# A change to a kernel

A Trainium2 kernel in Tile for eight cores. Each change is traced through the code before it is run; then its result is given, and at the end why.

## The inputs

From the reference program:

~~~python
kernel_name = 'mk_xattn_ffn_d1_seqx_r8_6848a2'
~~~

The reference program's inputs, by name, type and shape, before any split over the cores:

~~~text
x: bfloat16 [4, 256, 256]
ctx_1024: bfloat16 [4, 256, 128]
L0_xattn_in_proj_w: bfloat16 [256, 128]
L0_xattn_conv_w: bfloat16 [256, 4]
L0_xattn_conv_b: bfloat16 [256]
L0_xattn_x_proj_w: bfloat16 [40, 256]
L0_xattn_dt_proj_w: bfloat16 [256, 8]
L0_xattn_dt_proj_b: bfloat16 [256]
L0_xattn_A_log: bfloat16 [256, 16]
L0_xattn_D: bfloat16 [256]
L0_ffn_w_gate: bfloat16 [256, 8]
L0_ffn_w1: bfloat16 [8, 256, 512]
L0_ffn_w3: bfloat16 [8, 256, 512]
L0_ffn_w2: bfloat16 [8, 512, 256]
~~~

## The kernel

This version passes the check below.

~~~python
from contextlib import ExitStack
import concourse.bass as bass
import concourse.tile as tile
from concourse import mybir
from concourse.replica_groups import get_cc_xor_peer_info
F32 = mybir.dt.float32
BF16 = mybir.dt.bfloat16
ACT = mybir.ActivationFunctionType
ALU = mybir.AluOpType
GROUPS = [list(range(8))]
def input_shard_spec():
    ab = ("core_a", "core_b")
    return {
        "x": (ab, "hbm", None),
        "ctx_1024": (ab, None, None),
        "L0_xattn_dt_proj_w": ("hbm", None),
        "L0_xattn_dt_proj_b": ("hbm",),
        "L0_xattn_A_log": ("hbm", None),
        "L0_xattn_D": ("hbm",),
    }
BDVE = (0, 1)
WARM = (1, 0, 0, 0, 0, 0, 0, 0)
def kernel(tc: tile.TileContext, ins: dict, outs: list) -> None:
    nc = tc.nc
    eng = mybir.EngineType
    with (
        tc.sbuf_pool(name="const", bufs=1) as cp,
        tc.sbuf_pool(name="work", bufs=4) as wp,
        tc.manual_schedule(engines={eng.PE, eng.Activation, eng.DVE, eng.Pool, eng.SP}),
    ):
        with ExitStack() as ctx:
            _body(ctx, tc, nc, ins, outs[0], cp, wp)
def _body(ctx, tc, nc, ins, out, cp, wp):
    ctx_sb = cp.tile([128, 2, 128], BF16, name="ctx_sb")
    win_sb = cp.tile([128, 2, 128], BF16, name="win_sb")
    cw_sb = cp.tile([128, 2, 4], BF16, name="cw_sb")
    cb_sb = cp.tile([128, 2], BF16, name="cb_sb")
    xpw_sb = cp.tile([40, 256], BF16, name="xpw_sb")
    dtw_sb = cp.tile([128, 8], BF16, name="dtw_sb")
    dtb_sb = cp.tile([128, 1], BF16, name="dtb_sb")
    alog_sb = cp.tile([128, 16], BF16, name="alog_sb")
    d_sb = cp.tile([128, 1], BF16, name="d_sb")
    x_sb = cp.tile([128, 256], BF16, name="x_sb")
    wg_sb = cp.tile([128, 2, 8], BF16, name="wg_sb")
    w1_sb = cp.tile([128, 8, 2, 512], BF16, name="w1_sb")
    w3_sb = cp.tile([128, 8, 2, 512], BF16, name="w3_sb")
    w2_sb = cp.tile([128, 8, 4, 256], BF16, name="w2_sb")
    nc.sync.dma_start(out=cw_sb[:], in_=ins["L0_xattn_conv_w"].rearrange("(c p) k -> p c k", p=128))
    nc.sync.dma_start(out=win_sb[:], in_=ins["L0_xattn_in_proj_w"].rearrange("(c p) d -> p c d", p=128))
    nc.sync.dma_start(out=ctx_sb[:], in_=ins["ctx_1024"][0].rearrange("(c p) d -> p c d", p=128))
    nc.sync.dma_start(out=xpw_sb[:], in_=ins["L0_xattn_x_proj_w"][:])
    nc.sync.dma_start(out=dtw_sb[:], in_=ins["L0_xattn_dt_proj_w"][:])
    nc.sync.dma_start(out=x_sb[:], in_=ins["x"][0])
    nc.sync.dma_start(out=cb_sb[:], in_=ins["L0_xattn_conv_b"].rearrange("(c p) -> p c", p=128))
    ident = cp.tile([128, 128], BF16, name="ident")
    nc.gpsimd.memset(ident[:], 0.0)
    nc.gpsimd.affine_select(out=ident[:], in_=ident[:], compare_op=ALU.not_equal, fill=1.0, base=0,
                            pattern=[[-1, 128]], channel_multiplier=1)
    nident = cp.tile([128, 128], BF16, name="nident")
    nc.gpsimd.memset(nident[:], 0.0)
    nc.gpsimd.affine_select(out=nident[:], in_=nident[:], compare_op=ALU.not_equal, fill=-1.0, base=0,
                            pattern=[[-1, 128]], channel_multiplier=1)
    nc.sync.dma_start(out=alog_sb[:], in_=ins["L0_xattn_A_log"][:])
    nc.sync.dma_start(out=dtb_sb[:], in_=ins["L0_xattn_dt_proj_b"].rearrange("(p o) -> p o", o=1))
    nc.sync.dma_start(out=d_sb[:], in_=ins["L0_xattn_D"].rearrange("(p o) -> p o", o=1))
    nc.sync.dma_start(out=wg_sb[:], in_=ins["L0_ffn_w_gate"].rearrange("(k p) e -> p k e", p=128))
    for e in range(8):
        nc.sync.dma_start(out=w1_sb[:, e], in_=ins["L0_ffn_w1"][e].rearrange("(k p) i -> p k i", p=128))
        nc.sync.dma_start(out=w3_sb[:, e], in_=ins["L0_ffn_w3"][e].rearrange("(k p) i -> p k i", p=128))
        nc.sync.dma_start(out=w2_sb[:, e], in_=ins["L0_ffn_w2"][e].rearrange("(k p) i -> p k i", p=128))
    slide = cp.tile([128, 248], BF16, name="slide")
    zz = cp.tile([128, 240], BF16, name="zz")
    nc.vector.memset(zz[:], 0.0)
    nc.vector.memset(slide[:], 0.0)
    mhalf = cp.tile([128, 1], F32, name="mhalf")
    nc.vector.memset(mhalf[:], -0.5)
    eps = cp.tile([128, 1], F32, name="eps")
    nc.vector.memset(eps[:], 1e-5)
    hT = cp.tile([128, 260], BF16, name="hT")
    nc.vector.memset(hT[:, 0:4], 0.0)
    dA_bufs = []
    for i in range(4):
        t = cp.tile([128, 2, 256], F32, name=f"dA{i}")
        nc.vector.memset(t[:, :, 0:1], 0.0)
        dA_bufs.append(t)
    gsel = cp.tile([128, 16], BF16, name="gsel")
    e8m = cp.tile([128, 8], BF16, name="e8m")
    cwf = cp.tile([128, 2, 4], F32, name="cwf")
    recv_x = cp.tile([128, 128], BF16, name="recv_x")
    recv_o = [cp.tile([128, n, 256], BF16, name=f"recv_o{i}") for i, n in enumerate((3, 4))]
    for t in recv_o:
        nc.vector.memset(t[:], 0.0)
    scr = cp.tile([128, 1], F32, name="scr")
    nc.scalar.activation(scr[:], mhalf[:], ACT.Silu)
    sel = cp.tile([128, 16, 16, 8], BF16, name="sel")
    nc.gpsimd.tensor_copy(sel[:], nident[:].rearrange("p (g k) -> p g k", k=8).unsqueeze(2).to_broadcast([128, 16, 16, 8]))
    st0 = cp.tile([128, 6], F32, name="st0")
    mv0 = cp.tile([128, 2], F32, name="mv0")
    rs0 = cp.tile([128, 1], F32, name="rs0")
    ve0 = cp.tile([128, 1], F32, name="ve0")
    nb0 = cp.tile([128, 1], F32, name="nb0")
    sz = cp.tile([128, 256], BF16, name="sz")
    wk = cp.tile([128, 2, 4, 128], BF16, name="wk")
    dg = cp.tile([128, 2, 4, 128], BF16, name="dg")
    u = cp.tile([128, 2, 256], BF16, name="u")
    uo = cp.tile([128, 256], BF16, name="uo")
    xpT = cp.tile([128, 2, 40], BF16, name="xpT")
    dtT = cp.tile([8, 128], BF16, name="dtT")
    m_sb = cp.tile([128, 2, 128], BF16, name="m_sb")
    bw = cp.tile([128, 2, 2, 128], BF16, name="bw")
    am = cp.tile([128, 16, 8], BF16, name="am")
    arep = cp.tile([128, 16], F32, name="arep")
    dd = cp.tile([128, 128], BF16, name="dd")
    dd2 = cp.tile([128, 2, 256], BF16, name="dd2")
    bc = cp.tile([128, 2, 256], BF16, name="bc")
    pt = ctx.enter_context(tc.psum_pool(name="pt", bufs=2))
    def small(shape, dtype, name):
        return pt.tile(shape, dtype, name=name, tag="small")
    with tc.psum_pool(name="pro", bufs=1) as pp:
        ht_ps = pp.tile([128, 512], BF16, name="ht_ps")
        wk0_ps = [pp.tile([128, 256], F32, name=f"wk0_ps{i}") for i in range(2)]
        wk1_ps = pp.tile([128, 512], F32, name="wk1_ps")
        xc_ps = [pp.tile([128, 256], F32, name=f"xc_ps{c}") for c in range(2)]
        hT_ps, tp_ps = ht_ps[:, 0:256], ht_ps[:, 256:512]
        warm_ps = small([128, 512], F32, "warm_ps")
        def warm(n, cols):
            for _ in range(n):
                nc.tensor.matmul(warm_ps[:, 0:cols], lhsT=zz[:, 0:128], rhs=zz[:, 0:cols], start=True, stop=True)
        warm(11, 240)
        warm(3, 64)
        mv_ps = small([128, 2, 256], F32, "mv_ps")
        v_ps = mv_ps[:, 1, :]
        with nc.allow_low_precision(reason="0/1 selector"):
            nc.vector.tensor_reduce(out=slide[:, 120:128], in_=ident[:].rearrange("p (n k) -> p k n", k=8),
                                    axis=mybir.AxisListType.X, op=ALU.add)
            nc.vector.tensor_reduce(out=gsel[:], in_=ident[:].rearrange("p (g k) -> p g k", k=8),
                                    axis=mybir.AxisListType.X, op=ALU.add)
        nc.vector.tensor_copy(e8m[:], slide[:, 120:128])
        for c in range(2):
            nc.vector.tensor_tensor(out=dg[:, c], in0=ident[:].unsqueeze(1).to_broadcast([128, 4, 128]),
                                    in1=cw_sb[:, c, :].unsqueeze(2).to_broadcast([128, 4, 128]), op=ALU.mult)
        for i in range(2):
            nc.tensor.matmul(wk0_ps[i][:], lhsT=win_sb[:, 0, :], rhs=dg[:, 0, 2 * i:2 * i + 2].rearrange("p k e -> p (k e)"), start=True, stop=True)
        for c in range(2):
            nc.tensor.transpose(ht_ps[:, c * 128:(c + 1) * 128], ctx_sb[:, c, :], ident[:])
        nc.scalar.copy(wk[:, 0, 0:2].rearrange("p k e -> p (k e)"), wk0_ps[0][:])
        nc.vector.tensor_copy(wk[:, 0, 2:4].rearrange("p k e -> p (k e)"), wk0_ps[1][:])
        nc.scalar.copy(hT[:, 3:259], hT_ps)
        nc.tensor.matmul(wk1_ps[:], lhsT=win_sb[:, 1, :], rhs=dg[:, 1].rearrange("p k e -> p (k e)"), start=True, stop=True)
        nc.tensor.transpose(ht_ps[0:8, 384:512], dtw_sb[:], ident[:])
        nc.scalar.copy(dtT[:], ht_ps[0:8, 384:512])
        nc.vector.tensor_copy(wk[:, 1].rearrange("p k e -> p (k e)"), wk1_ps[:])
        nc.vector.bn_stats(out=st0[:], in_=x_sb[:])
        nc.vector.bn_aggr(out=mv0[:], in_=st0[:])
        nc.vector.tensor_scalar(out=ve0[:], in0=mv0[:, 1:2], scalar1=1e-5, scalar2=None, op0=ALU.add)
        nc.gpsimd.tensor_tensor(out=rs0[:], in0=ve0[:], in1=mhalf[:], op=ALU.pow)
        pid = nc.vector.partition_id()
        half = nc.vector.snap(pid % 2)
        other = nc.vector.snap(1 - half)
        for c in range(2):
            for k in range(4):
                nc.tensor.matmul(xc_ps[c][:], lhsT=wk[:, c, k, :], rhs=hT[:, k:k + 256], start=(k == 0), stop=(k == 3))
            nc.scalar.activation(u[:, c, :], xc_ps[c][:], ACT.Silu, bias=cb_sb[:, c:c + 1])
        for i in range(2):
            nc.tensor.matmul(mv_ps[:, 0, i * 128:(i + 1) * 128], lhsT=xpw_sb[0:8, i * 128:(i + 1) * 128], rhs=dtT[:], start=True, stop=True)
        nc.vector.tensor_copy(m_sb[:].rearrange("p c e -> p (c e)"), mv_ps[:, 0, :])
        for c in range(2):
            nc.tensor.transpose(ht_ps[:, 256 + c * 40:256 + (c + 1) * 40], xpw_sb[:, c * 128:(c + 1) * 128], ident[0:40, 0:40])
        nc.vector.tensor_copy(xpT[:].rearrange("p c k -> p (c k)"), tp_ps[:, 0:80])
        for c in range(2):
            nc.vector.tensor_scalar(out=bw[:, c, 0].rearrange("p (n k) -> p n k", k=8),
                                    in0=xpT[:, c, 8:24].unsqueeze(2).to_broadcast([128, 16, 8]), scalar1=-1.0, scalar2=None, op0=ALU.mult)
            nc.vector.tensor_copy(bw[:, c, 1].rearrange("p (n k) -> p n k", k=8),
                                  xpT[:, c, 24:40].unsqueeze(2).to_broadcast([128, 16, 8]))
        for c in range(2):
            nc.tensor.matmul(v_ps, lhsT=m_sb[:, c, :], rhs=u[:, c, :], start=(c == 0), stop=(c == 1))
        nc.vector.tensor_copy(uo[:], u[:, bass.ds(half, 1), :])
        nc.scalar.activation(dd2[:, 0, :], v_ps, ACT.Softplus, bias=dtb_sb[:])
        bc_ps = small([128, 2, 256], F32, "bc_ps")
        for t in range(2):
            for c in range(2):
                nc.tensor.matmul(bc_ps[:, t, :], lhsT=bw[:, c, t, :], rhs=u[:, c, :], start=(c == 0), stop=(c == 1))
        nc.vector.tensor_tensor(out=am[:], in0=alog_sb[:].unsqueeze(2).to_broadcast([128, 16, 8]),
                                in1=e8m[:].unsqueeze(1).to_broadcast([128, 16, 8]), op=ALU.mult)
        nc.vector.tensor_copy(bc[:], bc_ps[:])
        a_ps = small([128, 16], F32, "a_ps")
        nc.tensor.matmul(a_ps[:], lhsT=am[:].rearrange("p n k -> p (n k)"), rhs=gsel[:], start=True, stop=True)
        nc.vector.tensor_tensor(out=dd2[:, 1, :], in0=dd2[:, 0, :], in1=uo[:], op=ALU.mult)
        nc.scalar.activation(arep[:], a_ps[:], ACT.Exp)
    with tc.psum_pool(name="pbig", bufs=3) as pbig:
        y_ps = small([128, 256], F32, "y_ps")
        reps, cs_t, pend, done_y = {}, {}, [], 0
        def emit_rep(q):
            reps[q] = [pbig.tile([128, 2, 256], F32, name=f"rep{t}") for t in range(2)]
            for t in range(2):
                for i in range(2):
                    nc.tensor.matmul(reps[q][t][:, i, :], lhsT=sel[:, 2 * q + i].rearrange("p n k -> p (n k)"),
                                     rhs=dd2[:, t, :], start=True, stop=True)
        def emit_y(q):
            for i in range(2):
                g = 2 * q + i
                nc.tensor.matmul(y_ps[:], lhsT=slide[:, 120 - 8 * g:248 - 8 * g], rhs=cs_t[q][:, i, :],
                                 start=False, stop=(g == 15))
        def emit_cmul(q, e, gs=(0, 2)):
            if q not in cs_t:
                cs_t[q] = wp.tile([128, 2, 256], BF16, name="cs", bufs=8)
            n = gs[1] - gs[0]
            e.tensor_tensor(out=cs_t[q][:, gs[0]:gs[1], :], in0=s_ts[q][:, gs[0]:gs[1], :],
                            in1=bc[:, 1, :].unsqueeze(1).to_broadcast([128, n, 256]), op=ALU.mult)
        def warm(n, cols):
            for _ in range(n):
                nc.tensor.matmul(warm_ps[:, 0:cols], lhsT=ident[:], rhs=w1_sb[:, 0, 0, 0:cols], start=True, stop=True)
        emit_rep(0)
        emit_rep(1)
        emit_rep(2)
        du_t, b_ts, s_ts = {}, {}, {}
        def emit_du(q):
            du_t[q] = wp.tile([128, 2, 256], BF16, name="du")
            nc.scalar.copy(du_t[q][:], reps[q][1][:])
        def emit_dA(q):
            for i in range(2):
                g = 2 * q + i
                nc.scalar.activation(dA_bufs[q % 4][:, i, 1:256], reps[q][0][:, i, 1:256], ACT.Exp, scale=arep[:, g:g + 1])
        def emit_b(q):
            b_ts[q] = wp.tile([128, 2, 256], BF16, name="b_t")
            (nc.vector if q in BDVE else nc.gpsimd).tensor_tensor(
                out=b_ts[q][:], in0=reps[q][1][:] if q in BDVE else du_t[q][:], in1=bc[:, 0, :].unsqueeze(1).to_broadcast([128, 2, 256]), op=ALU.mult)
        def emit_scan(q):
            s_ts[q] = wp.tile([128, 2, 256], BF16, name="s", bufs=8)
            nc.vector.tensor_tensor_scan(out=s_ts[q][:].rearrange("p g l -> p (g l)"),
                                         data0=dA_bufs[q % 4][:].rearrange("p g l -> p (g l)"),
                                         data1=b_ts[q][:].rearrange("p g l -> p (g l)"), initial=0.0, op0=ALU.mult, op1=ALU.add)
        emit_b(0)
        emit_b(1)
        emit_dA(0)
        emit_dA(1)
        emit_du(2)
        emit_rep(3)
        emit_du(3)
        warm_ps = small([128, 512], F32, "warm_ps")
        pool_order = {0: (2, 3), 1: (4,), 2: (5,), 3: (6, "C1"), 4: (7, "C2"), 5: ("C3",)}
        dve_c = {1: (0,), 4: (4,), 5: (5,), 6: (6,), 7: (7,)}
        y_order = {2: (0,), 4: (1,), 5: (4,), 6: (2, 5), 7: (3,)}
        for q in range(8):
            if q == 1:
                nc.vector.tensor_tensor(out=dd[:], in0=ident[:], in1=d_sb[:].to_broadcast([128, 128]), op=ALU.mult)
                xp = cp.tile([128, 2, 128], BF16, name="xp")
                for i, h in ((0, half), (1, other)):
                    nc.vector.tensor_copy(xp[:, i, :], x_sb[:, bass.ds(h * 128, 128)])
                nc.vector.tensor_scalar(out=nb0[:], in0=mv0[:, 0:1], scalar1=rs0[:], scalar2=-1.0, op0=ALU.mult, op1=ALU.mult)
                nc.tensor.matmul(y_ps[:], lhsT=dd[:], rhs=uo[:], start=True, stop=False)
            emit_scan(q)
            for it in pool_order.get(q, ()):
                if isinstance(it, str):
                    emit_cmul(int(it[1]), nc.gpsimd, (0, 1) if it == "C3" else (0, 2))
                else:
                    if it not in du_t:
                        if it not in reps:
                            emit_rep(it)
                        emit_du(it)
                    emit_b(it)
            if q + 2 < 8:
                if q + 2 not in reps:
                    emit_rep(q + 2)
                emit_dA(q + 2)
            for p in dve_c.get(q, ()):
                emit_cmul(p, nc.vector)
            if q == 6:
                emit_cmul(3, nc.vector, (1, 2))
            if WARM[q]:
                warm(WARM[q], 512)
            for p in y_order.get(q, ()):
                emit_y(p)
        nc.scalar.activation(sz[:], x_sb[:], ACT.Silu, bias=nb0[:], scale=rs0[:])
        emit_y(6)
        emit_y(7)
    bk = ctx.enter_context(tc.psum_pool(name="bk", bufs=6))
    def bank(shape, name):
        return bk.tile(shape, F32, name=name, tag="bank")
    g_own = cp.tile([128, 128], BF16, name="g_own")
    g_oth = cp.tile([128, 128], BF16, name="g_oth")
    nc.vector.tensor_tensor(out=g_oth[:], in0=y_ps[:, bass.ds(other * 128, 128)], in1=sz[:, bass.ds(other * 128, 128)], op=ALU.mult)
    nc.vector.tensor_tensor(out=g_own[:], in0=y_ps[:, bass.ds(half * 128, 128)], in1=sz[:, bass.ds(half * 128, 128)], op=ALU.mult)
    res = [cp.tile([128, 128], BF16, name=f"res{i}") for i in range(2)]
    with tc.collective(replica_groups=GROUPS, shared_outs=[recv_x[:], recv_o[0][:], recv_o[1][:]], sems=3) as cc:
        sx, *so = cc.sems
        for arm in tc.SwitchCoreId([mybir.EngineType.Pool], n=128):
            peer = get_cc_xor_peer_info(arm.logical, 1)
            cc.remote_dma(recv_x[:], g_oth[:], remote_sem=sx, pid=peer.peer_pid, routing_id=peer.peer_routing_id, dma_engine_mask=peer.peer_dma_mask)
            cc.wait_inc(sx, bin(peer.peer_dma_mask).count("1"), acquire=[recv_x[:]])
        st1 = cp.tile([128, 2, 6], F32, name="st1")
        mv1 = cp.tile([128, 2], F32, name="mv1")
        rs1 = cp.tile([128, 1], F32, name="rs1")
        x2_ps = small([128, 2, 128], F32, "x2_ps")
        warm_ps = bank([128, 512], "warm_ps")
        def warm(n, cols):
            for _ in range(n):
                nc.tensor.matmul(warm_ps[:, 0:cols], lhsT=ident[:], rhs=w1_sb[:, 0, 0, 0:cols], start=True, stop=True)
        nc.tensor.matmul(x2_ps[:, 0, :], lhsT=ident[:], rhs=xp[:, 0, :], start=True, stop=False)
        nc.tensor.matmul(x2_ps[:, 0, :], lhsT=g_own[:], rhs=ident[:], start=False, stop=True)
        nc.vector.bn_stats(out=st1[:, 0, :], in_=x2_ps[:, 0, :])
        nc.tensor.matmul(x2_ps[:, 1, :], lhsT=ident[:], rhs=xp[:, 1, :], start=True, stop=False)
        warm(3, 128)
        nc.tensor.matmul(x2_ps[:, 1, :], lhsT=recv_x[:], rhs=ident[:], start=False, stop=True)
        nc.vector.bn_stats(out=st1[:, 1, :], in_=x2_ps[:, 1, :])
        nc.vector.bn_aggr(out=mv1[:], in_=st1[:])
        nc.scalar.activation(rs1[:], mv1[:, 1:2], ACT.Abs_reciprocal_sqrt, bias=eps[:])
        scr2 = cp.tile([128, 1], F32, name="scr2")
        nc.scalar.activation(scr2[:], mhalf[:], ACT.Silu)
        xn = cp.tile([128, 256], BF16, name="xn")
        nc.vector.tensor_scalar(out=xn[:], in0=x2_ps[:].rearrange("p i e -> p (i e)"), scalar1=mv1[:, 0:1], scalar2=rs1[:], op0=ALU.subtract, op1=ALU.mult)
        warm(12, 128)
        xt_ps = small([128, 2, 128], BF16, "xt_ps")
        xT = cp.tile([128, 2, 128], BF16, name="xT")
        for k in range(2):
            nc.tensor.transpose(xt_ps[:, k, :], xn[:, k * 128:(k + 1) * 128], ident[:])
        warm(4, 128)
        nc.vector.tensor_copy(xT[:, bass.ds(half, 1), :], xt_ps[:, 0, :].unsqueeze(1))
        nc.vector.tensor_copy(xT[:, bass.ds(other, 1), :], xt_ps[:, 1, :].unsqueeze(1))
        x2 = cp.tile([128, 256], F32, name="x2")
        for i, h in ((0, half), (1, other)):
            nc.vector.tensor_copy(x2[:, bass.ds(h * 128, 128)], x2_ps[:, i, :])
        a_t, b_t, hh_t = {}, {}, {}
        acc = [None, None]
        def up(e, js=(0, 1, 2, 3)):
            n = len(js) * 128
            a_t[e, js] = bank([128, n], "a")
            b_t[e, js] = bank([128, n], "b")
            for t, w in ((a_t, w1_sb), (b_t, w3_sb)):
                for i, j in enumerate(js):
                    for k in range(2):
                        nc.tensor.matmul(t[e, js][:, i * 128:(i + 1) * 128], lhsT=w[:, e, k, j * 128:(j + 1) * 128],
                                         rhs=xT[:, k, :], start=(k == 0), stop=(k == 1))
        def act(e, js=(0, 1, 2, 3)):
            n = len(js) * 128
            sa = wp.tile([128, n], BF16, name=f"sa{n}")
            nc.scalar.activation(sa[:], a_t[e, js][:], ACT.Silu)
            hh = cp.tile([128, n], BF16, name=f"hh{e}_{js[0]}")
            nc.vector.tensor_tensor(out=hh[:], in0=b_t[e, js][:], in1=sa[:], op=ALU.mult)
            for i, j in enumerate(js):
                hh_t[e, j] = hh[:, i * 128:(i + 1) * 128]
        def down(e, h, pool=small):
            cols = slice(h * 128, (h + 1) * 128)
            o_ps = bank([128, 128], "o") if pool is bank else small([128, 128], F32, "o_ps")
            for j in range(4):
                nc.tensor.matmul(o_ps[:], lhsT=hh_t[e, j], rhs=w2_sb[:, e, j, cols], start=(j == 0), stop=(j == 3))
            src = x2[:, cols] if e == 0 else acc[h][:]
            acc[h] = res[h] if e == 7 else wp.tile([128, 128], F32, name=f"acc{h}")
            nc.vector.scalar_tensor_tensor(out=acc[h][:], in0=o_ps[:], scalar=wt[:, e:e + 1], in1=src, op0=ALU.mult, op1=ALU.add)
        lg_ps = small([128, 8], F32, "lg_ps")
        for k in range(2):
            nc.tensor.matmul(lg_ps[:], lhsT=xT[:, k, :], rhs=wg_sb[:, k, :], start=(k == 0), stop=(k == 1))
        th = cp.tile([128, 8], F32, name="th")
        nc.scalar.activation(th[:], lg_ps[:], ACT.Tanh, scale=1.0 / 30.0)
        up(0)
        m8 = cp.tile([128, 8], F32, name="m8")
        nc.vector.max(out=m8[:], in_=th[:])
        nm = cp.tile([128, 1], F32, name="nm")
        nc.vector.tensor_scalar(out=nm[:], in0=m8[:, 0:1], scalar1=-15.0, scalar2=None, op0=ALU.mult)
        t2 = cp.tile([128, 8], F32, name="t2")
        nc.scalar.activation(t2[:], th[:], ACT.Tanh, scale=15.0, bias=nm[:])
        act(0)
        den = cp.tile([128, 8], F32, name="den")
        nc.vector.tensor_scalar(out=den[:], in0=t2[:], scalar1=-1.0, scalar2=1.0, op0=ALU.mult, op1=ALU.add)
        nc.vector.reciprocal(out=den[:], in_=den[:])
        pr = cp.tile([128, 8], F32, name="pr")
        psum_ = cp.tile([128, 1], F32, name="psum_")
        nc.vector.scalar_tensor_tensor(out=pr[:], in0=t2[:], scalar=1.0, in1=den[:], op0=ALU.add, op1=ALU.mult, accum_out=psum_[:])
        rp = cp.tile([128, 1], F32, name="rp")
        nc.vector.reciprocal(out=rp[:], in_=psum_[:])
        mk = cp.tile([128, 8], F32, name="mk")
        nc.vector.tensor_scalar(out=mk[:], in0=th[:], scalar1=m8[:, 1:2], scalar2=rp[:], op0=ALU.is_ge, op1=ALU.mult)
        wt = cp.tile([128, 8], F32, name="wt")
        nc.vector.tensor_tensor(out=wt[:], in0=mk[:], in1=pr[:], op=ALU.mult)
        up(1)
        act(1)
        up(2)
        for e in range(2, 7):
            act(e)
            down(e - 2, 0)
            down(e - 2, 1)
            if e < 6:
                up(e + 1)
        up(7, (0, 1))
        up(7, (2, 3))
        act(7, (0, 1))
        down(5, 0)
        down(5, 1)
        act(7, (2, 3))
        down(6, 0, bank)
        down(6, 1, bank)
        down(7, 0)
        down(7, 1, bank)
        for arm in tc.SwitchCoreId([mybir.EngineType.Pool], n=128):
            r = arm.logical % 8
            base = arm.logical - r
            if r:
                to = get_cc_xor_peer_info(arm.logical, r)
                far = int(r >= 4)
                for h in range(2):
                    cc.remote_dma(recv_o[far][:, r - (4 if far else 1), h * 128:(h + 1) * 128], res[h][:], remote_sem=so[far],
                                  pid=to.peer_pid, routing_id=to.peer_routing_id, dma_engine_mask=to.peer_dma_mask)
            else:
                for far, ranks in enumerate((range(1, 4), range(4, 8))):
                    total = sum(bin(get_cc_xor_peer_info(base + i, i).peer_dma_mask).count("1") for i in ranks)
                    cc.wait_inc(so[far], 2 * total, acquire=[recv_o[far][:]])
    ov = out.rearrange("b (h p) d -> p (b h) d", p=128)
    nc.sync.dma_start(out=ov[:, 1:4, :], in_=recv_o[0][:])
    nc.sync.dma_start(out=ov[:, 4:8, :], in_=recv_o[1][:])
    for h in range(2):
        nc.scalar.dma_start(out=ov[:, 0, h * 128:(h + 1) * 128], in_=res[h][:])
~~~

## The check

Each version is built for the chip and then run in the instruction-level simulator with its race detector on. The run must end, and the outputs must be finite and agree with the reference within bounds. A version can fail by a data race, a semaphore race, a deadlock, NaN or inf, wrong values, a read of memory that it has not written, or a refusal by the build. The simulator fills memory that was never written with NaN and refuses most reads of bytes that still belong to an earlier tile. Tile gives a tile its slot at its first write; tiles of one tag take their slots in the order in which the code first writes them, while other ready work may be reordered; a deadlock over slots is found when the kernel is built. The race detector takes semaphore waits and drains, with what follows from them, as order. Queue order serves between TensorE's matmuls and transposes, except in the row-tile case below; on another engine it does not order a compute instruction's write after an earlier compute instruction's read, whatever the distance. It also counts as data races, when nothing orders them, two engines on one PSUM bank and 32-partition quadrant, reads included; two matmuls from different row tiles of one tiling mode into one bank and quadrant; and two Pool instructions in which different Q7 cores both read or both write the same 16 partitions, the cores being counted from each operand's start partition. A wait on an engine's compute instruction covers its earlier compute instructions. Most reads of SBUF or PSUM bytes last written under another tensor's name are refused, padding included.

## Change 1, to the kernel above

~~~diff
--- before.py
+++ after.py
@@ -19,6 +19,7 @@
         "L0_xattn_D": ("hbm",),
     }
 BDVE = (0, 1)
+WPRO = (4, 4)
 WARM = (1, 0, 0, 0, 0, 0, 0, 0)
 def kernel(tc: tile.TileContext, ins: dict, outs: list) -> None:
     nc = tc.nc
@@ -88,8 +89,9 @@
     cwf = cp.tile([128, 2, 4], F32, name="cwf")
     recv_x = cp.tile([128, 128], BF16, name="recv_x")
     recv_o = [cp.tile([128, n, 256], BF16, name=f"recv_o{i}") for i, n in enumerate((3, 4))]
-    for t in recv_o:
-        nc.vector.memset(t[:], 0.0)
+    pid = nc.vector.partition_id()
+    half = nc.vector.snap(pid % 2)
+    other = nc.vector.snap(1 - half)
     scr = cp.tile([128, 1], F32, name="scr")
     nc.scalar.activation(scr[:], mhalf[:], ACT.Silu)
     sel = cp.tile([128, 16, 16, 8], BF16, name="sel")
@@ -123,9 +125,9 @@
         xc_ps = [pp.tile([128, 256], F32, name=f"xc_ps{c}") for c in range(2)]
         hT_ps, tp_ps = ht_ps[:, 0:256], ht_ps[:, 256:512]
         warm_ps = small([128, 512], F32, "warm_ps")
-        def warm(n, cols):
+        def warm(n, cols, dst=None):
             for _ in range(n):
-                nc.tensor.matmul(warm_ps[:, 0:cols], lhsT=zz[:, 0:128], rhs=zz[:, 0:cols], start=True, stop=True)
+                nc.tensor.matmul((dst or warm_ps)[:, 0:cols], lhsT=zz[:, 0:128], rhs=zz[:, 0:cols], start=True, stop=True)
         warm(11, 240)
         warm(3, 64)
         mv_ps = small([128, 2, 256], F32, "mv_ps")
@@ -154,9 +156,8 @@
         nc.vector.bn_aggr(out=mv0[:], in_=st0[:])
         nc.vector.tensor_scalar(out=ve0[:], in0=mv0[:, 1:2], scalar1=1e-5, scalar2=None, op0=ALU.add)
         nc.gpsimd.tensor_tensor(out=rs0[:], in0=ve0[:], in1=mhalf[:], op=ALU.pow)
-        pid = nc.vector.partition_id()
-        half = nc.vector.snap(pid % 2)
-        other = nc.vector.snap(1 - half)
+        for t in recv_o:
+            nc.gpsimd.memset(t[:], 0.0)
         for c in range(2):
             for k in range(4):
                 nc.tensor.matmul(xc_ps[c][:], lhsT=wk[:, c, k, :], rhs=hT[:, k:k + 256], start=(k == 0), stop=(k == 3))
@@ -172,6 +173,7 @@
                                     in0=xpT[:, c, 8:24].unsqueeze(2).to_broadcast([128, 16, 8]), scalar1=-1.0, scalar2=None, op0=ALU.mult)
             nc.vector.tensor_copy(bw[:, c, 1].rearrange("p (n k) -> p n k", k=8),
                                   xpT[:, c, 24:40].unsqueeze(2).to_broadcast([128, 16, 8]))
+        warm(WPRO[0], 128, xc_ps[0])
         for c in range(2):
             nc.tensor.matmul(v_ps, lhsT=m_sb[:, c, :], rhs=u[:, c, :], start=(c == 0), stop=(c == 1))
         nc.vector.tensor_copy(uo[:], u[:, bass.ds(half, 1), :])
@@ -180,19 +182,20 @@
         for t in range(2):
             for c in range(2):
                 nc.tensor.matmul(bc_ps[:, t, :], lhsT=bw[:, c, t, :], rhs=u[:, c, :], start=(c == 0), stop=(c == 1))
+        warm(WPRO[1], 128, xc_ps[0])
         nc.vector.tensor_tensor(out=am[:], in0=alog_sb[:].unsqueeze(2).to_broadcast([128, 16, 8]),
                                 in1=e8m[:].unsqueeze(1).to_broadcast([128, 16, 8]), op=ALU.mult)
+        a_ps = mv_ps[:, 0, 0:16]
+        nc.tensor.matmul(a_ps, lhsT=am[:].rearrange("p n k -> p (n k)"), rhs=gsel[:], start=True, stop=True)
+        nc.vector.tensor_tensor(out=dd2[:, 1, :], in0=dd2[:, 0, :], in1=uo[:], op=ALU.mult)
         nc.vector.tensor_copy(bc[:], bc_ps[:])
-        a_ps = small([128, 16], F32, "a_ps")
-        nc.tensor.matmul(a_ps[:], lhsT=am[:].rearrange("p n k -> p (n k)"), rhs=gsel[:], start=True, stop=True)
-        nc.vector.tensor_tensor(out=dd2[:, 1, :], in0=dd2[:, 0, :], in1=uo[:], op=ALU.mult)
-        nc.scalar.activation(arep[:], a_ps[:], ACT.Exp)
+        nc.scalar.activation(arep[:], a_ps, ACT.Exp)
     with tc.psum_pool(name="pbig", bufs=3) as pbig:
         y_ps = small([128, 256], F32, "y_ps")
         reps, cs_t, pend, done_y = {}, {}, [], 0
-        def emit_rep(q):
+        def emit_rep(q, order=(0, 1)):
             reps[q] = [pbig.tile([128, 2, 256], F32, name=f"rep{t}") for t in range(2)]
-            for t in range(2):
+            for t in order:
                 for i in range(2):
                     nc.tensor.matmul(reps[q][t][:, i, :], lhsT=sel[:, 2 * q + i].rearrange("p n k -> p (n k)"),
                                      rhs=dd2[:, t, :], start=True, stop=True)
@@ -211,8 +214,8 @@
             for _ in range(n):
                 nc.tensor.matmul(warm_ps[:, 0:cols], lhsT=ident[:], rhs=w1_sb[:, 0, 0, 0:cols], start=True, stop=True)
         emit_rep(0)
-        emit_rep(1)
-        emit_rep(2)
+        emit_rep(1, (1, 0))
+        emit_rep(2, (1, 0))
         du_t, b_ts, s_ts = {}, {}, {}
         def emit_du(q):
             du_t[q] = wp.tile([128, 2, 256], BF16, name="du")
~~~

### Trace

1. The hunks in order.
 - `WPRO = (4, 4)` adds two repeat counts.
 - The two `recv_o` memsets leave VectorE, and `pid`, `half`, `other` move up to that place.
 - The first `warm` gains `dst=None` and writes `(dst or warm_ps)[:, 0:cols]`.
 - The memsets of `recv_o` reappear on `nc.gpsimd`, after the `pow` into `rs0`.
 - `warm(WPRO[0], 128, xc_ps[0])` goes before the `v_ps` matmuls, and `warm(WPRO[1], 128, xc_ps[0])` after the `bc_ps` matmuls.
 - `a_ps` stops being a tile of tag `small` and becomes `mv_ps[:, 0, 0:16]`; the `bc` copy moves behind the `dd2[:, 1, :]` product.
 - `emit_rep` gains `order`; calls 1 and 2 use `(1, 0)`.

2. Registers. `half` and `other` are values made by `nc.vector.snap`, first used in `nc.vector.tensor_copy(uo[:], u[:, bass.ds(half, 1), :])`. Later uses are the `xp`, `g_oth`, `g_own`, `xT` and `x2` lines, all on VectorE. The new definition stands before each of them, nothing rewrites `pid`, and the same engine owns them. This closes with the `uo` line.

3. Memsets on Pool. The tiles are [128, 3, 256] and [128, 4, 256] BF16 in SBUF, starting at partition 0, so the operand is legal for GpSimd and each Q7 core writes its own 16 partitions. Neighbours on Pool are the `pow` into `rs0` before and `emit_b(2)` after (the `sel` copy is earlier); they touch other tiles.

4. Could a peer's write reach `recv_o` on the receiving core before the Pool memset there is complete? The tiles are named in `shared_outs=[recv_x[:], recv_o[0][:], recv_o[1][:]]`, so the memset is a tracked earlier writer of what the collective takes over. The senders issue into `recv_o[far]` only after `down(7, ...)` has produced `res[h]`. The ready signal's code is not printed. There is also a printed chain behind the memsets: `emit_b(2)` on Pool follows them, `emit_scan(2)` on VectorE waits for it, and `y_ps` and `g_oth` follow from that scan. A wait on an engine's compute instruction covers its earlier compute instructions, so on this core `g_oth` is ordered after the memsets, and Pool's first `cc.remote_dma(recv_x[:], g_oth[:], ...)` waits for `g_oth`. The ready signal for `recv_o` itself rests on the tracked dependency; nothing printed breaks it.

5. Who writes `recv_o` where no peer sends? On ranks other than 0 only the memset writes it, and the final `nc.sync.dma_start(out=ov[:, 1:4, :], in_=recv_o[0][:])` reads it. Both memsets are still there for all 3 + 4 blocks, so no unwritten byte is read.

6. The warm matmuls into `xc_ps[0]`. The tile is [128, 256] F32, one bank; columns 0:128 are taken. Its last reader is `nc.scalar.activation(u[:, 0, :], xc_ps[0][:], ACT.Silu, ...)`, earlier in the code. Does the first warm matmul overwrite it too soon? It is a write after a read of one tile by two engines, which Tile orders by its access history. The second reader, of `xc_ps[1]`, is in another bank because PSUM tiles are padded to a bank.
 The values are `zz` times `zz`, both memset to 0.0; trips 1 to 4 all carry `start=True, stop=True` and nothing reads the result. `dst or warm_ps` evaluates a tile's truth; nothing printed makes a tile false, and were it false the result would be a late write to the old `warm_ps`. That class is not shown, so a small doubt stays.

7. Does the late use of `xc_ps[0]` outlive its pool? Pool `pro` holds `ht_ps`, two `wk0_ps`, `wk1_ps` and two `xc_ps`: 6 banks, with 2 in `pt`, 8 in all. The second warm is inside the `with`; `pbig` then takes 3 + 3 banks. A `rep` matmul over that bank follows on TensorE, where writes land in issue order, and it starts with `start=True` over all columns that are read: [:, 0, :] and [:, 1, :], 256 each.

8. `a_ps` inside `mv_ps`. [128, 2, 256] F32 is 2048 bytes: exactly one bank, with `v_ps` in the upper half. The `a_ps` matmul writes bytes 0 to 63 with `start=True`. The Trainium skill's PSUM page says such a matmul clears the written bits of the whole bank but not the data. Both `v_ps` matmuls have been issued before it, c = 0 and c = 1, so that sum is closed and its data stays.
 Earlier reader of those bytes: `nc.vector.tensor_copy(m_sb..., mv_ps[:, 0, :])`, whose product the `v_ps` matmuls already needed.

9. Bank conflict: can TensorE write `a_ps` while ScalarE reads `v_ps` in the Softplus line? The bytes are disjoint but the bank and quadrants are shared, which the PSUM page counts as a collision. Both are accesses of the one tensor `mv_ps`, and Tile serializes any same-bank pair of two engines within a tensor. The Softplus comes first in the code, so the matmul waits for it. The Exp then reads `a_ps` after the matmul as a true dependence.

10. Does that new wait make a cycle under `manual_schedule`? ScalarE runs Softplus, then Exp. TensorE runs `v_ps`, `bc_ps`, four warms, then `a_ps`, waiting for Softplus and `am`. VectorE runs `uo`, `am`, `dd2[:, 1]`, `bc`; `dd2[:, 1]` needs Softplus, which needs `v_ps` and the loaded bias `dtb_sb`. Each edge points backwards in code order.

11. Slots of tag `small`, two. First writes were `warm_ps`, `mv_ps`, `bc_ps`, `a_ps`, then the second `warm_ps` (at q = 0, `WARM[0]` is 1), then `y_ps` at q = 1. Now `a_ps` drops out. `bc_ps` takes the first `warm_ps` slot, as before. The second `warm_ps` needs either Exp (end of `mv_ps`) or the `bc` copy (end of `bc_ps`), both earlier in the code; `y_ps` gets the other. `x2_ps` takes the slot of the second `warm_ps`, and `xt_ps` waits for `g_own` to finish with `y_ps`. No held slot waits on a later tile.

12. `bc` copied later: its first readers are `emit_b(0)` and `emit_b(1)`, after the block. Closed by those lines.

13. `emit_rep(1, (1, 0))`: `rep0` and `rep1` are separate tags by name, so each tag still sees q = 0, 1, 2, 3 in that order. Three slots hold q = 0 to 2. `emit_rep(3)` waits for `emit_dA(0)` and `emit_b(0)`, issued before it. Indices `reps[q][t]` and `dd2[:, t, :]` still agree, so values hold.

14. No fault was found. The riskiest new access is the `a_ps` matmul into the bank that Softplus reads; it is closed because both are slices of `mv_ps`, with `nc.scalar.activation(dd2[:, 0, :], v_ps, ACT.Softplus, ...)` ahead of it. Next comes the Pool memset before remote writes, held by `shared_outs`. The forecast is that the version passes.

Verdict before the run: it passes the check (chance of passing: 88 in 100).

### Result

The version passed the check.

## Why change 1 passed

A near version deadlocked:

~~~text
concourse.bass_interp.DeadlockException: Deadlock detected!
Tile bc_ps_288 (needed by I-289, InstMatmult from kernel.py::184) is waiting for a slot of tag 'small' of pool 'pt' (bufs=2); all of that tag's slots are held by mv_ps_237, warm_ps_222.
If the tiles on a line above must be live at the same time, raise bufs= for their tag or give some of them another tag.
Core 0, ins I-290, InstMatmult from kernel.py::184 deadlocked waiting for instruction I-289, InstMatmult from kernel.py::184 to start in instruction I-290
Core 0, ins I-291, InstMatmult from kernel.py::184 deadlocked waiting for instruction I-290, InstMatmult from kernel.py::184 to start in instruction I-291
[cut]
~~~

From that version to this one:

~~~diff
--- before.py
+++ after.py
@@ -126,7 +126,7 @@
         hT_ps, tp_ps = ht_ps[:, 0:256], ht_ps[:, 256:512]
         warm_ps = small([128, 512], F32, "warm_ps")
-        def warm(n, cols):
+        def warm(n, cols, dst=None):
             for _ in range(n):
-                nc.tensor.matmul(warm_ps[:, 0:cols], lhsT=zz[:, 0:128], rhs=zz[:, 0:cols], start=True, stop=True)
+                nc.tensor.matmul((dst or warm_ps)[:, 0:cols], lhsT=zz[:, 0:128], rhs=zz[:, 0:cols], start=True, stop=True)
         warm(11, 240)
         warm(3, 64)
@@ -174,5 +174,5 @@
             nc.vector.tensor_copy(bw[:, c, 1].rearrange("p (n k) -> p n k", k=8),
                                   xpT[:, c, 24:40].unsqueeze(2).to_broadcast([128, 16, 8]))
-        warm(WPRO[0], 128)
+        warm(WPRO[0], 128, xc_ps[0])
         for c in range(2):
             nc.tensor.matmul(v_ps, lhsT=m_sb[:, c, :], rhs=u[:, c, :], start=(c == 0), stop=(c == 1))
@@ -183,5 +183,5 @@
             for c in range(2):
                 nc.tensor.matmul(bc_ps[:, t, :], lhsT=bw[:, c, t, :], rhs=u[:, c, :], start=(c == 0), stop=(c == 1))
-        warm(WPRO[1], 128)
+        warm(WPRO[1], 128, xc_ps[0])
         nc.vector.tensor_tensor(out=am[:], in0=alog_sb[:].unsqueeze(2).to_broadcast([128, 16, 8]),
                                 in1=e8m[:].unsqueeze(1).to_broadcast([128, 16, 8]), op=ALU.mult)
~~~

The tightest place is tag `small` of pool `pt`, with `bufs=2`. In this change `a_ps = mv_ps[:, 0, 0:16]` keeps `mv_ps` live until the Exp into `arep`, behind the `bc_ps` matmuls. So `bc_ps` can only get the slot of the first `warm_ps`, and that tile must have no access left when `bc_ps` is first written.

`warm(WPRO[1], 128, xc_ps[0])` keeps this right: the extra matmuls go to a bank of pool `pro`, and the last access to the first `warm_ps` stays `warm(3, 64)`, ahead of `mv_ps`. The parameter `dst=None` makes that target possible.

The near version has `warm(WPRO[1], 128)` there instead, a write to `warm_ps` coded after the `bc_ps` matmuls. Its message names exactly this: `bc_ps_288` waits while `mv_ps_237` and `warm_ps_222` hold all slots. The warm matmuls stand behind the blocked I-289 on TensorE, which keeps its code order under `tc.manual_schedule`, and so does the `a_ps` matmul; neither slot can be freed.

The deciding rule, that tiles of one tag share `bufs` slots and a slot is freed only after its tile's last access, agrees with the message, which names the two holders; the last accesses that keep them live come from the code.

On a chip. No chip run of this version is shown, and a pass in the simulator leaves that open.

The trace in hindsight. Step 11 decided it: `bc_ps` takes the first `warm_ps` slot, with `mv_ps` held to the Exp. It leans on step 6, which sends the warm matmuls to `xc_ps[0]`; the trace did not spell out that a warm left on `warm_ps` after `bc_ps` would close a cycle. Recounted: 6 banks in `pro` plus 2 in `pt` make 8, and `a_ps` covers 64 bytes.

Step 6 left a doubt over `dst or warm_ps`. The result settles it: a tile that counted as false would give the near version's deadlock. Step 4 rested on the unprinted ready signal for `recv_o`; the pass agrees with it in the simulator only.

To carry over. When filler matmuls are added on a tile of a two-slot tag, or a new result is placed inside an older tile, find the new last access of each held tile and check that for at least one of them it does not stand, on the same in-order queue or through what it waits for, behind the first write of the next tile that needs a slot.
